# A change to a kernel

A Trainium2 kernel in raw Bass. Each change is traced through the code before it is run; then its result is given, and at the end why.

## The inputs

From the reference program:

~~~python
kernel_name = 'mk_xattn_ffn_d2_seqx_r8_838e70'
~~~

The reference program's inputs, by name, type and shape:

~~~text
x: float32 [128, 64, 128]
ctx_1024: float32 [128, 64, 128]
L0_xattn_igate_w: float32 [8, 384]
L0_xattn_igate_b: float32 [8]
L0_xattn_fgate_w: float32 [8, 384]
L0_xattn_fgate_b: float32 [8]
L0_xattn_ln_scale: float32 [128]
L0_ffn_router_w: float32 [8, 128]
L0_ffn_experts_bias: float32 [8]
L0_ffn_w1: float32 [8, 128, 256]
L0_ffn_w3: float32 [8, 128, 256]
L0_ffn_w2: float32 [8, 256, 128]
L0_ffn_sw1: float32 [1, 128, 256]
L0_ffn_sw3: float32 [1, 128, 256]
L0_ffn_sw2: float32 [1, 256, 128]
L1_xattn_Wq: float32 [128, 128]
L1_xattn_bq: float32 [128]
L1_xattn_Wk: float32 [128, 128]
L1_xattn_bk: float32 [128]
L1_xattn_Wv: float32 [128, 128]
L1_xattn_bv: float32 [128]
L1_xattn_Wp: float32 [128, 128]
L1_xattn_bp: float32 [128]
L1_ffn_w1: float32 [8, 128, 352]
L1_ffn_w3: float32 [8, 128, 352]
L1_ffn_w2: float32 [8, 352, 128]
~~~

## The kernel

This version passes the check below. Parts that the changes do not touch are left out, as marked.

~~~python
from contextlib import ExitStack
import numpy as np
import concourse.bass as bass
from concourse import mybir
F32 = mybir.dt.float32
BF16 = mybir.dt.bfloat16
F16 = mybir.dt.float16
U32 = mybir.dt.uint32
ACT = mybir.ActivationFunctionType
ALU = mybir.AluOpType
AX = mybir.AxisListType
B, S, D = 128, 64, 128
TOKENS = B * S
P = 128
TILES = 4
GROUP = TILES * P
GB = GROUP // S
GROUPS = TOKENS // GROUP
PAIRS = B // 2
LN_EPS = 1e-5
# ... lines 21 to 31 left out
E0, HID0 = 8, 256
# ... lines 33 to 42 left out
ONE = 1
SLOT_TILES = 2 * TOKENS // GROUP + E0 - 1
REGION = TOKENS + GROUP
# ... lines 46 to 49 left out
class Steps:
    def __init__(self, eng, sem):
        self.eng, self.sem, self.base, self.n = eng, sem, 0, 0
# ... lines 53 to 58 left out
class Semaphores:
    def __init__(self):
        self.rooms, self.named = {}, {}
    def clear(self, sp, phase):
        for sem in self.named[phase]:
# ... lines 64 to 66 left out
class Room:
    def __init__(self, nc, ctx, sems, phase):
        self.nc, self.ctx, self.phase, self.all_sems, self.from_zero = nc, ctx, phase, [], []
        self.sems = sems.rooms.setdefault(phase, ExitStack())
        sems.named[phase] = self.all_sems
    def sb(self, name, shape, dt=F32):
        return self.ctx.enter_context(self.nc.sbuf_tensor(f"{self.phase}_{name}", shape, dt))
    def ps(self, name, shape):
        return self.ctx.enter_context(self.nc.psum_tensor(f"{self.phase}_{name}", shape, F32))
    def sem(self, name):
        self.all_sems.append(self.sems.enter_context(self.nc.semaphore(f"{self.phase}_{name}")))
        return self.all_sems[-1]
    def pool_dma_sem(self, name):
        sem = self.sem(name)
        self.from_zero.append(sem)
        return sem
    def start_at_one(self, sp):
        for sem in self.all_sems:
            if sem not in self.from_zero:
                sp.sem_inc(sem, ONE)
    def sem2(self, name):
        return [self.sem(f"{name}{k}") for k in range(2)]
# ... lines 89 to 92 left out
class SplitWeights:
    def __init__(self, nc, ctx, sems):
        r = self.room = Room(nc, ctx, sems, "split")
        N = UNITS0 * HID0
        self.names = ("w1", "w3", "w2")
        self.table = r.sb("table", [P, UNITS0, 6, HID0], F16)
        self.hi, self.lo = ([self.table[:, :, 2 * w + part, :] for w in range(3)] for part in range(2))
        self.tops, self.top = r.sb("tops", [P, 3]), r.sb("top", [P, 2])
        self.one, self.scales = r.sb("one", [1, 2]), r.sb("scales", [1, 4])
        self.ones, self.all, self.square = r.sb("ones", [1, P]), r.sb("all", [P, 4]), r.sb("square", [P, 1])
        self.unscale, self.to_hidden, self.y_unscale = (r.sb(n, [P, 1]) for n in ("unscale", "to_hidden", "y_unscale"))
        self.half, self.minus_half = r.sb("half", [P, 1]), r.sb("minus_half", [P, 1])
        self.ident = r.sb("ident", [P, P])
        self.loaded, self.step = r.sem("loaded"), r.sem("step")
        self.fed = r.sem("fed")
# ... lines 108 to 110 left out
    def load(self, sp, a):
        sp.dma_start(self.ident[:, :], a["ident"]).then_inc(self.loaded, 16)
        for w, name in enumerate(self.names):
            sp.dma_start(self.raw[w][:, :], a[name].rearrange("d e f -> d (e f)")).then_inc(self.loaded, 16)
# ... lines 115 to 159 left out
class HeadBuffers:
    def __init__(self, nc, ctx, sems):
        r = self.room = Room(nc, ctx, sems, "heads")
        self.vheads = [r.sb(f"vheads{k}", [P, GB, HP1, 2, VW1]) for k in range(3)]
# ... lines 164 to 171 left out
class LayerNorm:
    def __init__(self, r):
        self.sums = [r.sb(f"sums{k}", [P, TILES, 6]) for k in range(2)]
        self.mv = [r.sb(f"mv{k}", [P, TILES, 2]) for k in range(2)]
        self.rstd = [r.sb(f"rstd{k}", [P, TILES]) for k in range(2)]
        self.shifted = [r.sb(f"shifted{k}", [P, TILES]) for k in range(2)]
        self.power = r.sb("power", [P, TILES])
        self.shifted_done, self.sums_done = r.sem("shifted_done"), r.sem("sums_done")
        self.var_done, self.rstd_done = r.sem("var_done"), r.sem("rstd_done")
    def statistics(self, v, n, k, x):
        for t in range(TILES):
            ins = v.bn_stats(self.sums[k][:, t, :], x[:, t, :])
        ins.then_inc(self.sums_done, 1)
        v.wait_ge(self.sums_done, ONE + n + 1)
        apart(v)
        for t in range(TILES):
            ins = v.bn_aggr(self.mv[k][:, t, :], self.sums[k][:, t, :])
        ins.then_inc(self.var_done, 1)
    def apply(self, v, n, k, x, y):
        v.wait_ge(self.rstd_done, ONE + n + 1)
        for t in range(TILES):
            ins = v.tensor_scalar(y[:, t, :], x[:, t, :], self.mv[k][:, t, 0:1], self.rstd[k][:, t:t + 1],
                                  ALU.subtract, ALU.mult)
        return ins
    def power_const(self, pool):
        pool.memset(self.power[:, :], -0.5).then_inc(self.shifted_done, 1)
    def root(self, pool, n, k):
        pool.wait_ge(self.var_done, ONE + n + 1)
        pool.wait_ge(self.rstd_done, ONE + n)
        apart(pool)
        pool.tensor_scalar(self.shifted[k][:, :], self.mv[k][:, :, 1], LN_EPS, None, ALU.add).then_inc(self.shifted_done, 1)
        pool.wait_ge(self.shifted_done, ONE + n + 2)
        pool.tensor_tensor(self.rstd[k][:, :], self.shifted[k][:, :], self.power[:, :], ALU.pow).then_inc(self.rstd_done, 1)
    def roots(self, pool, groups):
        self.power_const(pool)
        with pool.Fori(0, groups // 2) as j:
            for k in range(2):
                self.root(pool, 2 * j + k, k)
# ... lines 210 to 231 left out
def whole(t):
    return t[(slice(None),) * len(t.shape)]
def tiles_of(dram, g):
    return dram[bass.ds(g * GROUP, GROUP), :].rearrange("(t p) d -> p t d", p=P)
class Early:
    def __init__(self, nc, ctx):
        buf = lambda name, shape: ctx.enter_context(nc.sbuf_tensor(f"early_{name}", shape, F32))
        self.xnT, self.ctxT = buf("xnT", [D, TOKENS]), buf("ctxT", [D, TOKENS])
        self.floor = buf("floor", [P, PAIRS, H0])
def phase_gates(nc, sems, a, s, res, early, heads, split):
    with ExitStack() as ctx:
        r = Room(nc, ctx, sems, "gates")
        ident = r.sb("ident", [P, P])
        wq, wk, wv, wkv = (r.sb(n, [D, 2 * H0]) for n in ("wq", "wk", "wv", "wkv"))
        bias = r.sb("bias", [2 * H0, 1])
        xn = [r.sb(f"xn{k}", [P, TILES, D]) for k in range(2)]
        rows = [r.sb(f"rows{k}", [2 * H0, GROUP]) for k in range(2)]
        ln = LayerNorm(r)
        psT = [r.ps(f"psT{k}", [P, GROUP]) for k in range(2)]
        psG = [r.ps(f"psG{k}", [P, GROUP]) for k in range(2)]
        const_in, blank = r.sem("const_in"), r.sem("blank")
        x_in, ctx_in = [r.sem(f"x_in{g}") for g in range(GROUPS)], [r.sem(f"ctx_in{g}") for g in range(GROUPS)]
        xn_done, turned, summed = r.sem("xn_done"), r.sem("turned"), r.sem("summed")
        xnT_done, rows_done, rows_stored = r.sem("xnT_done"), r.sem("rows_done"), r.sem2("rows_stored")
        consts = ((ident, "ident"), (wq, "gate_wq"), (wk, "gate_wk"), (wv, "gate_wv"), (bias, "gate_b"))
# ... lines 257 to 259 left out
        def group(g):
            return slice(g * TILES, (g + 1) * TILES)
        @block.sync
        def _(sp):
            r.start_at_one(sp)
            split.room.start_at_one(sp)
            def load_x(g):
                sp.dma_start(res.x[:, group(g), :], a["x"][tokens(g), :].rearrange("(t p) d -> p t d", p=P)).then_inc(x_in[g], 16)
            load_x(0)
            for dst, src in consts:
                sp.dma_start(dst[:, :], a[src]).then_inc(const_in, 16)
            load_x(1)
            for g in range(GROUPS):
                sp.dma_start(early.ctxT[:, tokens(g)], a["ctxT"][:, tokens(g)]).then_inc(ctx_in[g], 16)
# ... lines 274 to 283 left out
        def _(v):
            def statistics(g):
                v.wait_ge(x_in[g], ONE + 16)
                ln.statistics(v, g, g % 2, res.x[:, group(g), :])
            def normalise(g):
                if g >= 2:
                    v.wait_ge(turned, ONE + g - 1)
                ln.apply(v, g, g % 2, res.x[:, group(g), :], xn[g % 2]).then_inc(xn_done, 1)
            statistics(0)
            v.wait_ge(const_in, ONE + 16 * len(consts))
            v.tensor_tensor(wkv[:, :], wk[:, :], wv[:, :], ALU.add).then_inc(const_in, 1)
# ... lines 295 to 300 left out
        def _(pe):
            def turn(g):
                pe.wait_ge(xn_done, ONE + g + 1)
# ... lines 304 to 308 left out
            pe.wait_ge(const_in, ONE + 16 * len(consts) + 1)
            turn(0)
            for g in range(GROUPS):
# ... lines 312 to 318 left out
                pe.matmul(psG[g % 2][0:2 * H0, :], wq[:, :], early.xnT[:, tokens(g)], start=False, stop=True).then_inc(summed, 1)
        @block.scalar
        def _(act):
            def xnT_out(g):
                act.wait_ge(turned, ONE + g + 1)
                act.activation(early.xnT[:, tokens(g)], psT[g % 2][:, :], ACT.Copy).then_inc(xnT_done, 1)
            act.wait_ge(const_in, ONE + 16 * len(consts))
            xnT_out(0)
            for g in range(GROUPS):
# ... lines 328 to 332 left out
                act.activation(rows[g % 2][:, :], psG[g % 2][0:2 * H0, :], ACT.Identity, bias=bias[:, 0:1]).then_inc(rows_done, 1)
# ... lines 334 to 338 left out
def phase_decay(nc, sems, a, s, split, early):
    N = H0 * S
    with ExitStack() as ctx:
        r = Room(nc, ctx, sems, "decay")
        ident = r.sb("ident", [P, P])
# ... lines 344 to 352 left out
        gates_in, const_in = r.sem("gates_in"), r.sem("const_in")
# ... lines 354 to 358 left out
        def _(sp):
            sems.clear(sp, "gates")
            r.start_at_one(sp)
            sp.dma_start(gates[:, :], s["gates"].rearrange("b h t -> b (h t)")).then_inc(gates_in, 16)
            sp.dma_start(keep[:, :], a["scan_keep"]).then_inc(const_in, 16)
            sp.dma_start(drop[:, :], a["scan_drop"]).then_inc(const_in, 16)
            sp.dma_start(ident[:, :], a["ident"]).then_inc(const_in, 16)
# ... lines 366 to 372 left out
        def _(v):
            step = Steps(v, dve_step)
            v.wait_ge(gates_in, ONE + 16)
            v.scalar_tensor_tensor(out=t1[:, :], in0=fg, scalar=-1.0, in1=fg, op0=ALU.mult, op1=ALU.max).then_inc(dve_done, 1)
            v.wait_ge(act_step, ONE + 1)
            v.tensor_scalar(t3[:, :], t2[:, :], 1.0, None, ALU.add).then_inc(dve_done, 1)
            v.wait_ge(const_in, ONE + 48)
# ... lines 380 to 383 left out
            def part(whole, parts, n, done):
                v.tensor_copy(parts[:, n, :], whole[:, :]).then_inc(done, 1)
# ... lines 386 to 393 left out
            v.tensor_tensor(neg_max[:, :], neg_peak[:, :], cs[:, :], ALU.subtract).then_inc(dve_done, 1)
# ... lines 395 to 400 left out
        def _(act):
# ... lines 402 to 412 left out
            act.activation(early.floor[:, :, :], psE[:, :].rearrange("p (h i) -> p i h", h=H0), ACT.Exp)
            split.prepare_scalar(act)
            act.wait_ge(a_stored, ONE + 16 * 2 * NSPLIT)
        @block.tensor
        def _(pe):
            pe.wait_ge(const_in, ONE + 48)
            pe.wait_ge(dve_done, ONE + 3)
            for h in range(H0):
                for b2 in range(2):
                    ins = pe.matmul(psE[b2 * S:(b2 + 1) * S, h * PAIRS:(h + 1) * PAIRS], neg_max[:, h * S:(h + 1) * S],
# ... lines 423 to 429 stand in the diff
        ln_scale, qmask, kmask = r.sb("ln_scale", [P, D]), r.sb("qmask", [D, HP0]), r.sb("kmask", [D, 2])
        vmask = r.sb("vmask", [P, 2])
        keys = [r.sb(f"keys{k}", [D, GB, 2, S]) for k in range(2)]
# ... lines 433 to 442 left out
        ln = LayerNorm(r)
# ... lines 444 to 447 left out
        const_in, blank = r.sem("const_in"), r.sem("blank")
        a_in, m_in, packed_in = r.sem2("a_in"), r.sem2("m_in"), r.sem2("packed_in")
        queries_done, keys_done, vals_done = r.sem("queries"), r.sem("keys"), r.sem("vals")
# ... lines 451 to 456 stand in the diff
        def group(g):
            return slice(g * TILES, (g + 1) * TILES)
        @block.sync
# ... lines 460 to 465 stand in the diff
            for dst, src in ((qmask, "qmask0"), (kmask, "kmask0"), (vmask, "vmask0"), (ln_scale, "ln_scale")):
                sp.dma_start(dst[:, :], a[src]).then_inc(const_in, 16)
            def load_values(g):
# ... lines 469 to 479 left out
            sp.wait_ge(const_in, ONE + 16 * 8)
            for g in range(GROUPS):
# ... lines 482 to 487 stand in the diff
                pool.wait_ge(const_in, ONE + 16 * 8)
                for k in range(2):
# ... lines 490 to 492 left out
            def build(g):
# ... lines 494 to 496 left out
                for n in range(2):
                    ins = pool.tensor_scalar(vals[g % 2][:, :, n, 0:DH0], packed[g % 2][:, :, :], vmask[:, n:n + 1], None, ALU.mult)
                ins.then_inc(vals_done, 1)
            def begin(g):
                k = g % 2
                ln.root(pool, g, k)
                if g >= 2:
                    pool.wait_ge(y_done, ONE + g - 1)
                pool.tensor_scalar(minus[k][:, :], ln.mv[k][:, :, 0], -1.0, None, ALU.mult).then_inc(minus_done, 1)
                pool.wait_ge(minus_done, ONE + g + 1)
                pool.wait_ge(ln.rstd_done, ONE + g + 1)
                pool.tensor_tensor(start[k][:, :], minus[k][:, :], ln.rstd[k][:, :], ALU.mult).then_inc(start_done, 1)
            def finish(g):
                k = g % 2
                pool.wait_ge(y_done, ONE + g + 1)
                pool.tensor_tensor(y[k][:, :, :], y[k][:, :, :], ln_scale[:, :].unsqueeze(1).to_broadcast([P, TILES, D]),
                                   ALU.mult).then_inc(ys_done, 1)
                pool.wait_ge(ys_done, ONE + g + 1)
                pool.tensor_tensor(res.x[:, group(g), :], res.x[:, group(g), :], y[k][:, :, :], ALU.add).then_inc(tail_done, 1)
# ... lines 516 to 567 left out
        def _(act):
# ... lines 569 to 589 left out
            def normalise(g):
# ... lines 591 to 593 left out
                if g >= 2:
                    act.wait_ge(tail_done, ONE + g - 1)
# ... lines 596 to 599 left out
            act.wait_ge(const_in, ONE + 16 * 8)
# ... lines 601 to 619 left out
        def _(v):
            steps = Steps(v, norm_step)
            def weigh(g, i):
# ... lines 623 to 627 left out
                v.scalar_tensor_tensor(out=cT[c][:, :], in0=psS[c][:, :], scalar=float(DH0) ** -0.5,
                                       in1=decay[c][:, :], op0=ALU.mult, op1=ALU.mult).then_inc(cT_done, 1)
            def divide(g):
# ... lines 631 to 635 left out
                least = [early.floor[:, g * TILES + 2 * i:g * TILES + 2 * i + 2, :] for i in range(2)]
                for i in range(2):
                    ins = v.scalar_tensor_tensor(out=norm[:, halves[i], :], in0=sums[i], scalar=-1.0,
                                                 in1=least[i], op0=ALU.mult, op1=ALU.max)
# ... lines 640 to 643 left out
                steps(v.tensor_scalar(norm[:, :, :], norm[:, :, :], CELL_EPS, None, ALU.add))
# ... lines 645 to 647 left out
                for i in range(2):
                    iv = inv[:, halves[i], :].rearrange("p t h -> p (t h)").unsqueeze(2).to_broadcast([P, 2 * H0, DH0])
                    ins = v.tensor_tensor(h[k][:, halves[i], :].rearrange("p t (h w) -> p (t h) w", h=H0),
                                          flat[i][:, :, 0:DH0], iv, ALU.mult)
# ... lines 652 to 657 stand in the diff
                if g:
# ... lines 659 to 687 stand in the diff
        shift, moved = r.sb("shift", [P, E0]), r.sb("moved", [P, GROUPS * TILES, 2])
        either = [r.sb(f"either{k}", [P, TILES, E0], BF16) for k in range(2)]
        before_ = [r.sb(f"before{k}", [P, E0], BF16) for k in range(2)]
# ... lines 691 to 694 left out
        count, full = r.sb("count", [P, E0]), r.sb("full", [P, E0, GROUPS])
        tiles, ends = r.sb("tiles", [P, E0]), r.sb("ends", [P, E0])
        past, past_tiles = r.sb("past", [P, SLOT_TILES, E0]), r.sb("past_tiles", [P, SLOT_TILES, E0])
# ... lines 698 to 704 stand in the diff
        h_lo = [[r.sb(f"h_lo{u}{c}", [P, GROUP], F16) for c in range(CH0)] for u in range(3)]
        wt = [r.sb(f"wt{k}", [P, 6, HID0], F16) for k in range(NW)]
        xs = [r.sb(f"xs{k}", [P, TILES, D]) for k in range(NB)]
        y = [r.sb(f"y{k}", [P, TILES, D]) for k in range(3)]
        psT, psR, psK = r.ps("psT", [P, GROUP]), r.ps("psR", [P, 512]), r.ps("psK", [P, 512])
# ... lines 710 to 716 stand in the diff
        scattered = [r.pool_dma_sem(f"scattered{q}") for q in range(4)]
        up_done, silu_done, h_done = r.sem("up"), r.sem("silu"), r.sem2("h")
        hi_done, lo_done, y_done, added = r.sem2("hi"), r.sem2("lo"), r.sem("y"), r.sem("added")
# ... lines 720 to 736 stand in the diff
            for e in range(E0):
                tail = sp.value_load(tails[0:1, e:e + 1], min_val=0, max_val=E0 * REGION - GROUP)
                sp.dma_start(s["xs"][bass.ds(tail, GROUP), :].rearrange("(p t) d -> p t d", p=P), y[0][:, :, :]).then_inc(tails_in, 16)
# ... lines 740 to 743 left out
            def load(j):
                b, u = j % NB, GROUPS + j
                row = sp.value_load(rows[0:1, j:j + 1], min_val=0, max_val=E0 * REGION)
                if j >= NB:
                    sp.wait_ge(turned, ONE + u - NB + 1)
                sp.dma_start(xs[b][:, :, :], s["xs"][bass.ds(row, GROUP), :].rearrange(
                    "(p t) d -> p t d", p=P)).then_inc(xs_in[b], 16)
# ... lines 751 to 756 left out
            for j in range(SLOT_TILES):
                if j + 4 < SLOT_TILES:
                    load(j + 4)
                store(j)
            for b in range(3):
                sp.wait_ge(y_out[b], ONE + 16 * len(range(b, SLOT_TILES, 3)))
        @block.gpsimd
        def _(pool):
            def scatter(g):
                pool.wait_ge(placed, ONE + g + 1)
                for t in range(TILES):
                    for n in range(2):
                        at = res.row[:, g * TILES + t, n:n + 1]
                        pool.indirect_dma_start(out=s["xs"], out_offset=bass.IndirectOffsetOnAxis(ap=at, axis=0),
                                                in_=xn[g % 4][:, t, :], in_offset=None).then_inc(scattered[g % 4], 16)
            def low_part(u):
                for c in range(CH0):
# ... lines 774 to 786 stand in the diff
        @block.tensor
        def _(pe):
            def turn(u):
                j = u - GROUPS
                if j < 0:
                    pe.wait_ge(xn_done, ONE + u + 1)
# ... lines 793 to 795 left out
                for t in range(TILES):
                    src = xn[u % 4] if j < 0 else xs[j % NB]
                    ins = pe.transpose(psT[:, t * P:(t + 1) * P], src[:, t, :], ident[:, :])
# ... lines 799 to 815 left out
            def total():
                pe.wait_ge(either_done, ONE + GROUPS + 1)
                pe.wait_ge(placed, ONE + GROUPS)
                pe.matmul(psK[:, 0:E0], every[:, :], before_[GROUPS % 2][:, :], start=True, stop=True).then_inc(counted, 1)
# ... lines 820 to 828 left out
            def up(u):
                pe.wait_ge(x_lo_done, ONE + u + 1)
                if u >= GROUPS:
                    pe.wait_ge(w_done, ONE + u - GROUPS + 1)
# ... lines 833 to 839 left out
            def down(u):
# ... lines 841 to 843 left out
                for t in range(TILES):
                    cols = slice(t * P, (t + 1) * P)
                    for c in range(CH0):
                        hi, lo = h_hi[u % 3][c][:, cols], h_lo[u % 3][c][:, cols]
                        pe.matmul(psY[:, t, :], hi, down_weights(u, 0, c), start=(c == 0), stop=False)
# ... lines 849 to 855 stand in the diff
                if g + 1 < GROUPS:
                    turn(g + 1)
                up(g)
# ... lines 859 to 876 left out
        def _(act):
# ... lines 878 to 886 left out
            def gate(u, c):
                act.wait_ge(up_done, ONE + CH0 * u + c + 1)
                act.wait_ge(h_done[c], ONE + u)
                act.activation(act_g[c][:, :], psG[c][:, :], ACT.Silu, scale=sw.unscale[:, 0:1]).then_inc(silu_done, 1)
# ... lines 891 to 914 left out
                gate(u, 1)
                high_part(u, 0)
            high_part(UNITS - 1, 1)
# ... lines 918 to 929 stand in the diff
                                       op0=ALU.mult, op1=ALU.subtract).then_inc(x_lo_done, 1)
            def choose(g):
                k = g % 2
                v.wait_ge(routed, ONE + g + 1)
                step(v.tensor_tensor(logits[:, :, :], psR[:, 0:T4].rearrange("p (t e) -> p t e", t=TILES),
                                     bias[:, :].unsqueeze(1).to_broadcast([P, TILES, E0]), ALU.add))
# ... lines 936 to 938 left out
                v.tensor_tensor(gap[:, group(g)], top[:, :, 0], top[:, :, 1], ALU.subtract).then_inc(gap_done, 1)
# ... lines 940 to 943 left out
                step(v.tensor_tensor(chosen[:, group(g), :, :], wheref[:, :, :].unsqueeze(3).to_broadcast([P, TILES, 2, E0]),
                                     iota[:, :].unsqueeze(1).unsqueeze(1).to_broadcast([P, TILES, 2, E0]), ALU.is_equal))
                if g >= 2:
                    v.wait_ge(counted, ONE + g - 1)
                v.tensor_tensor(either[k][:, :, :], chosen[:, group(g), 0, :], chosen[:, group(g), 1, :], ALU.add).then_inc(either_done, 1)
# ... lines 949 to 955 left out
            def place_(g):
# ... lines 957 to 963 left out
                v.tensor_copy(res.row[:, group(g), :], place[:, group(g), :]).then_inc(placed, 1)
            def gated(u, c):
# ... lines 966 to 968 left out
                v.scalar_tensor_tensor(out=hid[u % 2][c][:, :], in0=psU[c][:, :], scalar=sw.to_hidden[:, 0:1],
                                       in1=act_g[c][:, :], op0=ALU.mult, op1=ALU.mult).then_inc(h_done[c], 1)
            def low_part(u):
                for c in range(CH0):
                    v.wait_ge(hi_done[c], ONE + u + 1)
                    v.tensor_tensor(h_lo[u % 3][c][:, :], hid[u % 2][c][:, :], h_hi[u % 3][c][:, :],
                                    ALU.subtract).then_inc(lo_done[c], 1)
            def add(g):
                v.wait_ge(y_done, ONE + g + 1)
                v.scalar_tensor_tensor(out=res.x[:, group(g), :], in0=psY[:, :, :], scalar=sw.y_unscale[:, 0:1],
                                       in1=res.x[:, group(g), :], op0=ALU.mult, op1=ALU.add).then_inc(added, 1)
            def y_out_(u):
# ... lines 981 to 984 left out
                v.tensor_scalar(y[j % 3][:, :, :], psY[:, :, :], sw.y_unscale[:, 0:1], None, ALU.mult).then_inc(added, 1)
            def weights_of(j):
                owner_of = v.value_load(owners[0:1, j:j + 1], min_val=0, max_val=E0)
                v.tensor_copy(wt[j % NW][:, :, :], sw.table[:, bass.ds(owner_of, 1), :, :].rearrange(
                    "p e w h -> p (e w) h")).then_inc(w_done, 1)
            def map_tiles():
                v.wait_ge(counted, ONE + GROUPS + 1)
                step(v.tensor_copy(count[:, :], psK[:, 0:E0]))
                v.tensor_tensor(tails[:, :], count[:, :], region8[:, :], ALU.add).then_inc(tails_done, 1)
# ... lines 994 to 1002 left out
                step(v.tensor_reduce(begun[:, :], past_tiles[:, :, :], AX.X, ALU.add))
                step(v.tensor_tensor(offset[:, :], order[:, :], begun[:, :], ALU.subtract))
                step(v.tensor_scalar(offset[:, :], offset[:, :], float(GROUP), None, ALU.mult))
                step(v.scalar_tensor_tensor(out=first_row[:, :], in0=owner[:, :], scalar=float(REGION), in1=offset[:, :],
                                            op0=ALU.mult, op1=ALU.add))
                v.tensor_copy(owners[:, :], owner[:, :])
                v.tensor_scalar(rows[:, :], first_row[:, :], float(E0 * REGION), None, ALU.min).then_inc(map_done, 1)
                step(v.tensor_tensor(shift[:, :], ends[:, :], tiles[:, :], ALU.subtract))
                step(v.scalar_tensor_tensor(out=shift[:, :], in0=shift[:, :], scalar=float(GROUP), in1=region8[:, :],
                                            op0=ALU.mult, op1=ALU.subtract))
                step(v.tensor_tensor(chosen[:, :, :, :].rearrange("p g n e -> p (g n) e"),
                                     chosen[:, :, :, :].rearrange("p g n e -> p (g n) e"),
                                     shift[:, :].unsqueeze(1).to_broadcast([P, GROUPS * TILES * 2, E0]), ALU.mult))
                step(v.tensor_reduce(moved[:, :, :], chosen[:, :, :, :], AX.X, ALU.add))
                step(v.tensor_tensor(res.slot[:, :, :], place[:, :, :], moved[:, :, :], ALU.add))
            def shares():
                v.wait_ge(tanh_done, ONE + 1)
# ... lines 1020 to 1032 stand in the diff
                    low_x(g + 1)
                gated(g, 0)
# ... lines 1035 to 1042 stand in the diff
                    step(ins)
                    choose(g + 1)
                else:
                    ins.then_inc(either_done, 1)
                low_part(g)
                if g >= 2:
                    add(g - 2)
            map_tiles()
            add(GROUPS - 2)
            add(GROUPS - 1)
# ... lines 1053 to 1069 left out
def phase_attention(nc, sems, a, s, hb, res, ffn):
    HN, HM, HR = 2, 4, 2
    RH = D // HR
    with ExitStack() as ctx:
        r = Room(nc, ctx, sems, "attn")
        ident, identb = r.sb("ident", [P, P]), r.sb("identb", [P, P], BF16)
# ... lines 1076 to 1078 left out
        qbias, kbias, bias = r.sb("qbias", [D, HN]), r.sb("kbias", [D, HM]), r.sb("bias", [P, D])
# ... lines 1080 to 1082 left out
        xn, xnT = r.sb("xn", [P, TILES, D]), r.sb("xnT", [D, GROUP])
        ln = LayerNorm(r)
# ... lines 1085 to 1097 left out
        const_in, const_step = r.sem("const_in"), r.sem("const_step")
        ctx_in, stored = [r.sem(f"ctx_in{n}") for n in range(len(CTX_PARTS) - 1)], r.sem2("stored")
        picks_in = [r.pool_dma_sem(f"picks_in{k}") for k in range(2)]
        sum_step, x_done, xn_done, xb_done = r.sem("sum_step"), r.sem("x"), r.sem("xn"), r.sem("xb")
# ... lines 1102 to 1108 left out
        consts = tuple((t, a[n]) for t, n in (
# ... lines 1110 to 1113 left out
        def group(g):
            return slice(g * TILES, (g + 1) * TILES)
# ... lines 1116 to 1118 left out
        def _(sp):
            r.start_at_one(sp)
            ffn.room.start_at_one(sp)
            def load(n):
                part = slice(CTX_PARTS[n] * GROUP, CTX_PARTS[n + 1] * GROUP)
                sp.dma_start(ctxT[:, part], a["ctxT"][:, part]).then_inc(ctx_in[n], 16)
# ... lines 1125 to 1128 left out
            for dst, src in consts:
                sp.dma_start(whole(dst), src).then_inc(const_in, 16)
            for n in range(1, len(CTX_PARTS) - 1):
                load(n)
            for g in range(GROUPS):
                store(g)
                if g == GROUPS // 2:
                    sp.dma_start(ffn.ident[:, :], a["ident"]).then_inc(ffn.const_in, 16)
# ... lines 1137 to 1144 left out
        def _(pool):
# ... lines 1146 to 1153 left out
            def add_bias(g):
                pool.wait_ge(xn_done, ONE + g + 1)
                pool.tensor_tensor(res.x[:, group(g), :], res.x[:, group(g), :], bias[:, :].unsqueeze(1).to_broadcast([P, TILES, D]),
                                   ALU.add).then_inc(xb_done, 1)
# ... lines 1158 to 1171 left out
        def _(pe):
# ... lines 1173 to 1176 left out
            def turn(g):
                pe.wait_ge(xn_done, ONE + g + 1)
# ... lines 1179 to 1251 left out
            pe.wait_ge(const_in, ONE + 16 * len(consts))
# ... lines 1253 to 1291 left out
        def _(act):
            def k_out(g):
# ... lines 1294 to 1296 left out
                for m in range(HM):
                    ins = act.activation(keys[g % 3][:, :, m, :], psF[:, :].rearrange("p (b t) -> p b t", b=GB), ACT.Identity,
                                         bias=kbias[:, m:m + 1], scale=kmask[:, m:m + 1])
# ... lines 1300 to 1303 left out
            def q_out(g):
# ... lines 1305 to 1307 left out
                for n in range(HN):
                    ins = act.activation(queries[g % 3][:, :, n, :], psF[:, :].rearrange("p (b t) -> p b t", b=GB), ACT.Identity,
                                         bias=qbias[:, n:n + 1], scale=qmask[:, n:n + 1])
# ... lines 1311 to 1351 left out
        def _(v):
# ... lines 1353 to 1364 left out
            def statistics(g):
                v.wait_ge(x_done, ONE + g + 1)
                ln.statistics(v, g, g % 2, res.x[:, group(g), :])
# ... lines 1368 to 1387 left out
            def heads_out(g, i):
# ... lines 1389 to 1395 left out
                v.tensor_tensor(heads[:, i, :].rearrange("p (h w) -> p h w", w=DH1), o[:, :, 0:DH1],
                                inv[i % 2][:, :].unsqueeze(2).to_broadcast([P, H1, DH1]), ALU.mult).then_inc(heads_done, 1)
            def out_(g):
# ... lines 1399 to 1402 left out
                v.tensor_tensor(out[g % 2][:, :, :], psB[:, :].rearrange("p (t d) -> p t d", t=TILES), res.x[:, group(g), :],
                                ALU.add).then_inc(out_done, 1)
            v.wait_ge(const_in, ONE + 16 * len(consts))
            for n in range(HN):
                v.tensor_tensor(qbias[:, n:n + 1], bq[:, :], qmask[:, n:n + 1], ALU.mult).then_inc(const_step, 1)
            for m in range(HM):
                v.tensor_tensor(kbias[:, m:m + 1], bk[:, :], kmask[:, m:m + 1], ALU.mult).then_inc(const_step, 1)
            v.wait_ge(const_step, ONE + 7)
            v.tensor_tensor(bias[:, :], psB[:, 0:D], bp[:, :], ALU.add).then_inc(const_step, 1)
# ... lines 1412 to 1454 left out
class Ffn:
    def __init__(self, nc, ctx, sems):
        NC = len(CHUNKS1)
        r = self.room = Room(nc, ctx, sems, "ffn")
        self.ident = r.sb("ident", [P, P])
        self.w1 = [r.sb(f"w1{w}", [D, FF1]) for w in range(3)]
        self.w3 = [r.sb(f"w3{w}", [D, FF1]) for w in range(3)]
        self.w2 = [r.sb(f"w2{w}", [P, NC, D]) for w in range(3)]
        self.x = [r.sb(f"x{q}", [P, TILES, D]) for q in range(4)]
        self.xn = r.sb("xn", [P, TILES, D])
        self.ln = LayerNorm(r)
        self.const_in, self.w_in, self.x_in = r.sem("const_in"), [r.sem(f"w_in{w}") for w in range(3)], [r.sem(f"x_in{q}") for q in range(4)]
        self.xn_done, self.turned, self.xnT_done = r.sem("xn"), r.sem("turned"), r.sem("xnT")
        self.up_done, self.silu_done, self.h_done = r.sem("up"), r.sem("silu"), r.sem("h")
        self.y_done, self.out_done, self.stored = r.sem("y"), r.sem("out"), r.sem2("stored")
    def load(self, sp, s, p):
        for h in range(2):
            sp.dma_start(self.x[p % 4][h * S:(h + 1) * S, :, :], unit_rows(s["x3"], p, h)).then_inc(self.x_in[p % 4], 16)
    def load_weights(self, sp, a, e):
        w = e % 3
        for dst, src in ((self.w1, "f1"), (self.w3, "f3")):
            sp.dma_start(dst[w][:, :], a[src][e]).then_inc(self.w_in[w], 16)
        sp.dma_start(self.w2[w][:, :, :], a["f2"][e]).then_inc(self.w_in[w], 16)
    def statistics(self, v, p):
        v.wait_ge(self.x_in[p % 4], ONE + 32 * (p // 4 + 1))
        self.ln.statistics(v, p, p % 2, self.x[p % 4])
    def normalise(self, v, p):
        if p:
            v.wait_ge(self.turned, ONE + p)
        self.ln.apply(v, p, p % 2, self.x[p % 4], self.xn).then_inc(self.xn_done, 1)
def phase_ffn(nc, sems, a, s, early, x3_stored):
    UNITS = 2 * E1
    NC = len(CHUNKS1)
    with ExitStack() as ctx:
        r = Room(nc, ctx, sems, "ffn_rest")
        ln, w1, w3, w2, x, xn = early.ln, early.w1, early.w3, early.w2, early.x, early.xn
# ... lines 1491 to 1527 left out
        def _(pe):
            def turn(p):
                pe.wait_ge(early.xn_done, ONE + p + 1)
# ... lines 1531 to 1533 left out
                ins.then_inc(early.turned, 1)
# ... lines 1535 to 1550 left out
            pe.wait_ge(early.const_in, ONE + 16)
            turn(0)
            for p in range(UNITS):
                e = FFN_ORDER[p] // 2
                pe.wait_ge(early.w_in[e % 3], ONE + 48 * (e // 3 + 1))
# ... lines 1556 to 1565 left out
        def _(act):
            def xnT_out(p):
                act.wait_ge(early.turned, ONE + p + 1)
# ... lines 1569 to 1585 left out
        def _(v):
            def gated(p, c):
# ... lines 1588 to 1591 left out
                v.tensor_tensor(hT[p % 2][c][0:m, :], act_g[c][0:m, :], psU[c][0:m, :], ALU.mult).then_inc(h_done, 1)
            def out_(p):
# ... lines 1594 to 1596 left out
                v.tensor_tensor(out[p % 2][:, :, :], psY[:, :, :], x[p % 4][:, :, :], ALU.add).then_inc(out_done, 1)
            for p in range(UNITS):
# ... lines 1599 to 1605 left out
                if p + 2 < UNITS:
                    early.statistics(v, p + 2)
            out_(UNITS - 1)
SCRATCH = {
# ... lines 1610 to 1613 left out
    "ys": ([SLOT_TILES * GROUP, D], F32),
    "x3": ([TOKENS, D], F32),
}
def build(nc, a, out):
    s = {n: nc.dram_tensor(f"scratch_{n}", shape, dt).ap() for n, (shape, dt) in SCRATCH.items()}
    s["out"] = out
    sems = Semaphores()
    with ExitStack() as shared:
        res = Routing(nc, shared)
# ... lines 1623 to 1628 stand in the diff
                    split.hold_raw(raw)
# ... lines 1630 to 1638 stand in the diff
    for phase in list(sems.rooms):
        sems.free(phase)
def bf16_bits(constant):
    return (constant.view(np.uint32) >> 16).astype(np.uint16)
def layouts(i):
    i = {n: np.asarray(v) for n, v in i.items()}
    ctx = i["ctx_1024"].reshape(TOKENS, D)
# ... lines 1646 to 1648 left out
    units = lambda w, sw: np.concatenate([i[w], i[sw]], 0)
    values = ctx.reshape(B, S, HP0, 2, DH0).transpose(3, 1, 0, 2, 4)
# ... lines 1651 to 1668 left out
    return {
# ... lines 1670 to 1688 left out
        "region": rows(np.tile(np.arange(E0, dtype=np.float32) * REGION, TILES)),
# ... lines 1690 to 1716 left out
~~~

## The check

Each version is built for the chip and then run in the instruction-level simulator with its race detector on. The run must end, and the outputs must be finite and agree with the reference within bounds. A version can fail by a data race, a semaphore race, a deadlock, NaN or inf, wrong values, a read of memory that it has not written, or a refusal by the build. The simulator fills memory that was never written with NaN and refuses most reads of bytes that still belong to an earlier tile.

## Change 1, to the kernel above

~~~diff
--- before.py
+++ after.py
@@ -423,7 +423,7 @@
                                     ident[:, b2::2], start=True, stop=True)
             ins.then_inc(turned, 1)
             split.prepare_tensor(pe, psW)
-def phase_mlstm(nc, sems, a, s, early, res):
+def phase_mlstm(nc, sems, a, s, early, res, front):
     N = H0 * S
     with ExitStack() as ctx:
         r = Room(nc, ctx, sems, "mlstm")
@@ -451,6 +451,7 @@
         arg_done, qk_done, decay_done, cT_done = r.sem("arg"), r.sem("qk"), r.sem("decay"), r.sem("cT")
         values_done, norm_step, h_done = r.sem("values"), r.sem("norm_step"), r.sem("h")
         minus_done, start_done, y_done, ys_done, tail_done = r.sem("minus"), r.sem("start"), r.sem("y"), r.sem("ys"), r.sem("tail")
+        next_sums, next_step = r.sb("next_sums", [P, TILES, 6]), r.sem("next_step")
         block = ctx.enter_context(nc.Block())
         def tokens(g):
             return slice(g * GROUP, (g + 1) * GROUP)
@@ -460,6 +461,7 @@
         def _(sp):
             sems.clear(sp, "decay")
             r.start_at_one(sp)
+            front.room.start_at_one(sp)
             for k in range(2):
                 sp.dma_start(dk[k][:, :], a["decay_keys"].bitcast(BF16)).then_inc(const_in, 16)
                 sp.dma_start(dq[k][:, :, :], a["decay_queries"].bitcast(BF16)).then_inc(const_in, 16)
@@ -482,6 +484,8 @@
                 load_decay(g)
                 if g >= 2:
                     load_values(g)
+                if g == 2:
+                    front.load(sp)
         @block.gpsimd
         def _(pool):
             def ones():
@@ -652,6 +656,16 @@
                 ins.then_inc(h_done, 1)
                 v.wait_ge(h_done, ONE + g + 1)
                 ln.statistics(v, g, k, h[k])
+            def next_statistics(g):
+                v.wait_ge(tail_done, ONE + g + 1)
+                v.wait_ge(next_step, ONE + 2 * g)
+                for t in range(TILES):
+                    ins = v.bn_stats(next_sums[:, t, :], res.x[:, g * TILES + t, :])
+                ins.then_inc(next_step, 1)
+                v.wait_ge(next_step, ONE + 2 * g + 1)
+                for t in range(TILES):
+                    ins = v.bn_aggr(res.mv[:, g * TILES + t, :], next_sums[:, t, :])
+                ins.then_inc(next_step, 1)
             for g in range(GROUPS):
                 weigh(g, 0)
                 weigh(g, 1)
@@ -659,29 +673,49 @@
                     divide(g - 1)
                 weigh(g, 2)
                 weigh(g, 3)
+                if g >= 3:
+                    next_statistics(g - 3)
             divide(GROUPS - 1)
+            for g in range(GROUPS - 3, GROUPS):
+                next_statistics(g)
+class MoeInputs:
+    def __init__(self, nc, ctx, sems, a):
+        r = self.room = Room(nc, ctx, sems, "moe_in")
+        self.ident = r.sb("ident", [P, P])
+        self.router, self.bias, self.iota = r.sb("router", [D, E0]), r.sb("bias", [P, E0]), r.sb("iota", [P, E0])
+        self.earlier, self.every = r.sb("earlier", [P, P], BF16), r.sb("every", [P, P], BF16)
+        self.region, self.region8 = r.sb("region", [P, TILES * E0]), r.sb("region8", [P, E0])
+        self.steps512 = r.sb("steps512", [P, GROUPS])
+        self.order, self.ones8 = r.sb("order", [P, SLOT_TILES]), r.sb("ones8", [P, E0])
+        self.loaded = r.sem("loaded")
+        self.consts = ((self.ident, a["ident"]), (self.router, a["router"]), (self.bias, a["router_b"]), (self.iota, a["iota"]),
+                       (self.earlier, a["earlier"].bitcast(BF16)), (self.every, a["every"].bitcast(BF16)),
+                       (self.region, a["region"]), (self.region8, a["region8"]), (self.steps512, a["steps512"]),
+                       (self.order, a["order"]), (self.ones8, a["ones8"]))
+    def load(self, sp):
+        for dst, src in self.consts:
+            sp.dma_start(whole(dst), src).then_inc(self.loaded, 16)
 class Routing:
     def __init__(self, nc, ctx):
         self.x = ctx.enter_context(nc.sbuf_tensor("res_x", [P, GROUPS * TILES, D], F32))
         self.row = ctx.enter_context(nc.sbuf_tensor("res_row", [P, GROUPS * TILES, 2], U32))
         self.slot = ctx.enter_context(nc.sbuf_tensor("res_slot", [P, GROUPS * TILES, 2], U32))
         self.cw = ctx.enter_context(nc.sbuf_tensor("res_cw", [P, GROUPS * TILES, 2], F32))
-def phase_moe(nc, sems, a, s, sw, res):
+        self.mv = ctx.enter_context(nc.sbuf_tensor("res_mv", [P, GROUPS * TILES, 2], F32))
+def phase_moe(nc, sems, a, s, sw, res, front):
     T4 = TILES * E0
     UNITS = GROUPS + SLOT_TILES
     NB, NW = 5, 4
     with ExitStack() as ctx:
         r = Room(nc, ctx, sems, "moe")
-        ident = r.sb("ident", [P, P])
-        router, bias, iota = r.sb("router", [D, E0]), r.sb("bias", [P, E0]), r.sb("iota", [P, E0])
-        earlier, every = r.sb("earlier", [P, P], BF16), r.sb("every", [P, P], BF16)
-        region, steps512 = r.sb("region", [P, T4]), r.sb("steps512", [P, GROUPS])
-        order, ones8 = r.sb("order", [P, SLOT_TILES]), r.sb("ones8", [P, E0])
+        ident, router, bias, iota, earlier, every = front.ident, front.router, front.bias, front.iota, front.earlier, front.every
+        region, region8, steps512, order, ones8 = front.region, front.region8, front.steps512, front.order, front.ones8
         xn = [r.sb(f"xn{k}", [P, TILES, D]) for k in range(4)]
         xnT = [r.sb(f"xnT{k}", [D, GROUP]) for k in range(2)]
         x_hi = [r.sb(f"x_hi{k}", [D, GROUP], F16) for k in range(2)]
         x_lo = [r.sb(f"x_lo{k}", [D, GROUP], F16) for k in range(2)]
-        ln = LayerNorm(r)
+        shifted, power, rstd = (r.sb(n, [P, GROUPS * TILES]) for n in ("shifted", "power", "rstd"))
+        root_step, rstd_done = r.sem("root_step"), r.sem("rstd")
         logits, top = r.sb("logits", [P, TILES, E0]), r.sb("top", [P, TILES, 8])
         where, wheref = r.sb("where", [P, TILES, 8], U32), r.sb("wheref", [P, TILES, 2])
         chosen = r.sb("chosen", [P, GROUPS * TILES, 2, E0])
@@ -698,7 +732,7 @@
         owner, begun = r.sb("owner", [P, SLOT_TILES]), r.sb("begun", [P, SLOT_TILES])
         offset, first_row = r.sb("offset", [P, SLOT_TILES]), r.sb("first_row", [P, SLOT_TILES])
         rows, owners = r.sb("rows", [P, SLOT_TILES], U32), r.sb("owners", [P, SLOT_TILES], U32)
-        tails, region8 = r.sb("tails", [P, E0], U32), r.sb("region8", [P, E0])
+        tails = r.sb("tails", [P, E0], U32)
         act_g = [r.sb(f"act_g{c}", [P, GROUP]) for c in range(CH0)]
         hid = [[r.sb(f"hid{u}{c}", [P, GROUP]) for c in range(CH0)] for u in range(2)]
         h_hi = [[r.sb(f"h_hi{u}{c}", [P, GROUP], F16) for c in range(CH0)] for u in range(3)]
@@ -710,7 +744,7 @@
         psG = [r.ps(f"psG{c}", [P, GROUP]) for c in range(CH0)]
         psU = [r.ps(f"psU{c}", [P, GROUP]) for c in range(CH0)]
         psY = r.ps("psY", [P, TILES, D])
-        const_in, w_done = r.sem("const_in"), r.sem("w")
+        w_done = r.sem("w")
         blank_done, tails_done, tails_in = r.sem("blank"), r.sem("tails"), r.sem("tails_in")
         xn_done, turned, x_hi_done, x_lo_done = r.sem("xn"), r.sem("turned"), r.sem("x_hi"), r.sem("x_lo")
         routed, either_done, counted, placed = r.sem("routed"), r.sem("either"), r.sem("counted"), r.sem("placed")
@@ -720,17 +754,12 @@
         front_step, gap_done, tanh_done, map_done = r.sem("front_step"), r.sem("gap"), r.sem("tanh"), r.sem("map")
         xs_in = [r.sem(f"xs_in{k}") for k in range(NB)]
         y_out = [r.sem(f"y_out{k}") for k in range(3)]
-        consts = ((ident, a["ident"]), (router, a["router"]), (bias, a["router_b"]), (iota, a["iota"]),
-                  (earlier, a["earlier"].bitcast(BF16)), (every, a["every"].bitcast(BF16)), (region, a["region"]),
-                  (region8, a["region8"]), (steps512, a["steps512"]), (order, a["order"]), (ones8, a["ones8"]))
         block = ctx.enter_context(nc.Block())
         def group(g):
             return slice(g * TILES, (g + 1) * TILES)
         @block.sync
         def _(sp):
             r.start_at_one(sp)
-            for dst, src in consts:
-                sp.dma_start(whole(dst), src).then_inc(const_in, 16)
             sp.wait_ge(blank_done, ONE + 1)
             sp.dma_start(s["xs"][E0 * REGION:SLOT_ROWS, :].rearrange("(p t) d -> p t d", p=P), y[0][:, :, :]).then_inc(tails_in, 16)
             sp.wait_ge(tails_done, ONE + 1)
@@ -774,13 +803,12 @@
                     pool.wait_ge(hi_done[c], ONE + u + 1)
                     pool.tensor_tensor(h_lo[u % 3][c][:, :], hid[u % 2][c][:, :], h_hi[u % 3][c][:, :],
                                        ALU.subtract).then_inc(lo_done[c], 1)
+            pool.memset(power[:, :], -0.5).then_inc(root_step, 1)
+            pool.tensor_scalar(shifted[:, :], res.mv[:, :, 1], LN_EPS, None, ALU.add).then_inc(root_step, 1)
+            pool.wait_ge(root_step, ONE + 2)
+            pool.tensor_tensor(rstd[:, :], shifted[:, :], power[:, :], ALU.pow).then_inc(rstd_done, 1)
             pool.memset(y[0][:, :, :], 0.0).then_inc(blank_done, 1)
-            ln.power_const(pool)
-            for g in range(3):
-                ln.root(pool, g, g % 2)
             for g in range(GROUPS):
-                if g + 3 < GROUPS:
-                    ln.root(pool, g + 3, (g + 3) % 2)
                 scatter(g)
             for u in range(GROUPS, UNITS):
                 low_part(u)
@@ -849,7 +877,7 @@
                         pe.matmul(psY[:, t, :], hi, down_weights(u, 1, c), start=False, stop=False)
                         ins = pe.matmul(psY[:, t, :], lo, down_weights(u, 0, c), start=False, stop=(c == CH0 - 1))
                 ins.then_inc(y_done, 1)
-            pe.wait_ge(const_in, ONE + 16 * len(consts))
+            pe.wait_ge(front.loaded, ONE + 16 * len(front.consts))
             turn(0)
             route(0)
             for g in range(GROUPS):
@@ -918,12 +946,14 @@
         @block.vector
         def _(v):
             step = Steps(v, front_step)
-            def statistics(g):
-                ln.statistics(v, g, g % 2, res.x[:, group(g), :])
             def normalise(g):
                 if g >= 4:
                     v.wait_ge(scattered[g % 4], 16 * 2 * TILES * (g // 4))
-                ln.apply(v, g, g % 2, res.x[:, group(g), :], xn[g % 4]).then_inc(xn_done, 1)
+                for t in range(TILES):
+                    i = g * TILES + t
+                    ins = v.tensor_scalar(xn[g % 4][:, t, :], res.x[:, i, :], res.mv[:, i, 0:1], rstd[:, i:i + 1],
+                                          ALU.subtract, ALU.mult)
+                ins.then_inc(xn_done, 1)
             def low_x(u):
                 v.wait_ge(x_hi_done, ONE + u + 1)
                 v.scalar_tensor_tensor(out=x_lo[u % 2][:, :], in0=psT[:, :], scalar=X_SCALE, in1=x_hi[u % 2][:, :],
@@ -1020,13 +1050,11 @@
                 v.tensor_scalar(res.cw[:, :, 0], tanh[:, :], 0.5, 0.5, ALU.mult, ALU.add)
                 step(v.tensor_scalar(res.cw[:, :, 1], tanh[:, :], -0.5, 0.5, ALU.mult, ALU.add))
             step(v.memset(before_[0][:, :], 0.0))
-            statistics(0)
+            v.wait_ge(rstd_done, ONE + 1)
             normalise(0)
-            statistics(1)
             normalise(1)
-            statistics(2)
             low_x(0)
-            v.wait_ge(const_in, ONE + 16 * len(consts))
+            v.wait_ge(front.loaded, ONE + 16 * len(front.consts))
             choose(0)
             for g in range(GROUPS):
                 if g + 1 < GROUPS:
@@ -1035,8 +1063,6 @@
                 gated(g, 1)
                 if g + 2 < GROUPS:
                     normalise(g + 2)
-                if g + 3 < GROUPS:
-                    statistics(g + 3)
                 place_(g)
                 ins = carry(g)
                 if g + 1 < GROUPS:
@@ -1623,6 +1649,7 @@
         heads = HeadBuffers(nc, shared, sems)
         with ExitStack() as weights:
             split = SplitWeights(nc, weights, sems)
+            front = MoeInputs(nc, weights, sems, a)
             with ExitStack() as start:
                 early = Early(nc, start)
                 with ExitStack() as raw:
@@ -1630,9 +1657,9 @@
                     phase_gates(nc, sems, a, s, res, early, heads, split)
                     phase_decay(nc, sems, a, s, split, early)
                     sems.free("gates")
-                phase_mlstm(nc, sems, a, s, early, res)
+                phase_mlstm(nc, sems, a, s, early, res, front)
                 sems.free("decay")
-            phase_moe(nc, sems, a, s, split, res)
+            phase_moe(nc, sems, a, s, split, res, front)
         ffn = Ffn(nc, shared, sems)
         x3_stored = phase_attention(nc, sems, a, s, heads, res, ffn)
         phase_ffn(nc, sems, a, s, ffn, x3_stored)
~~~

### Trace

**1. Inventory of the diff.**
- `phase_mlstm` gains the argument `front`, buffer `next_sums` [128, 4, 6] and semaphore `next_step`.
- The sync stream of mlstm gains `front.room.start_at_one(sp)`, and `front.load(sp)` at g == 2.
- The vector stream of mlstm gains `next_statistics(g)`, which reads `res.x` and writes `res.mv`. It is called for g-3 inside the loop and for 13, 14, 15 after it.
- New class `MoeInputs` holds eleven constants and the semaphore `loaded`. It is allocated in the `weights` stack.
- `Routing` gains `mv` [128, 64, 2].
- `phase_moe` loses its own constants, `const_in`, the constant loads and `LayerNorm`. It gains `shifted`, `power`, `rstd` [128, 64], `root_step` and `rstd_done`.
- The Pool stream of moe computes all roots at once. PE and vector wait on `front.loaded`. `normalise` reads `res.mv` and `rstd`. The calls to `statistics` go.

**2. Names.** Is any removed name still used? `region8`, `order`, `ones8`, `steps512`, `iota` and `bias` are rebound from `front`. `T4` stays defined. `const_in` in moe had three users: the sync loads, PE and vector. All three are edited. `ln` in moe was used by Pool and vector, and every use appears in the diff. `TILES * E0` equals `T4` = 32, so the shape of `region` is unchanged.

**3. Semaphore `next_step`.** It is created through `r.sem` before the block, so `r.start_at_one(sp)` brings it to 1.
- g = 0: the first wait is for 1, which only the sync increment can give. The last `bn_stats` brings 2, the wait is for `ONE + 1` = 2, and the last `bn_aggr` brings 3.
- g = 1: waits for 3, then 4, leaving 5.
- g = 15: waits for 31, then 32, leaving 33.

The one `next_sums` buffer is rewritten only after the previous `bn_aggr` has counted, so write-after-read is covered. The read after write is covered by `v.wait_ge(next_step, ONE + 2 * g + 1)`. That is the explicit wait the Trainium skill's Vector page asks for, since it says the pipeline drain alone does not make such a read safe.

**4. The missing `apart(v)`.** `LayerNorm.statistics` has `apart(v)` between its wait and its `bn_aggr`; `next_statistics` does not. The body of `apart` is left out. Other reads follow a wait without it: `apply` after `rstd_done`, and Pool `finish` after `y_done`. The data order rests on the semaphore of step 3. What `apart` adds cannot be decided from the printed lines, so a small doubt stays.

**5. Ordering on `res.x` in mlstm.** `finish(g)` on Pool writes `res.x` for the group and increments `tail_done`. `next_statistics(g)` waits for `ONE + g + 1`, one increment per finish. At g = 0 the wait is for 2, at g = 15 for 17. No printed line writes that group again until `add` in moe.

**6. Can the new wait deadlock?** At vector iteration g, after `weigh(g, 3)`, vector waits for `finish(g - 3)`. At g = 3 that is `finish(0)`. Vector has by then run `divide(0)`, `divide(1)` and `divide(2)`, so `var_done` has been raised for groups 0 to 2. `begin(0)` needs `var_done` of group 0. Scalar's `normalise(0)` follows it, and `finish(0)` needs `y_done` = 2.

Does Pool or Scalar hold something ahead of it that needs `weigh(4, ...)`? Their loops are left out. The two-deep `h`, `minus`, `start` and `y` bound the lag: `begin(g)` waits for `y_done` of g-1's count, and Scalar's `normalise(g)` waits for `tail_done` at `ONE + g - 1`, meaning `finish(g - 2)`. A lag of three therefore sits behind the existing pipeline.

At g = 10, `finish(7)` needs `divide(7)`, which ran in iteration 8. At the end, `divide(15)` precedes the waits for 15, 16 and 17, so `finish(15)` has its input. No cycle appears in the printed lines.

**7. `front.loaded`.** Sync gives 1 in mlstm, then eleven loads give 176. PE and vector in moe wait for 1 + 16 * 11 = 177, the full total, so no partial DMA completion can meet it. Sync's increments precede the loads on its queue. No `sems.clear` names `moe_in`. Only PE's and vector's `const_in` waits guarded the constants before, and both are replaced one for one. `turn(0)` and `choose(0)` still follow their waits. PE's `every`, `earlier` and `router` reads come after its wait too.

**8. Lifetime of the front buffers.** They are entered into `weights` after `split` and before `start`, so they outlive `early`, mlstm and moe, and close with `weights` before `Ffn` is allocated. Nothing reuses their bytes while the loads are in flight across the phase boundary.

**9. `root_step` and `rstd_done`.** The sync start gives 1, memset gives 1, and `tensor_scalar` gives 1. `pool.wait_ge(root_step, ONE + 2)` is 3, needing all three whatever their order. This also separates the two Pool writers from the pow. `rstd_done` needs 2: one from sync and one from pow. Vector waits for it once, before `normalise(0)`, which covers all sixteen groups because `rstd` is written whole. All operands are in SBUF, so Pool may touch them. Shapes are [128, 64] throughout; `res.mv[:, :, 1]` is a stride-2 read.

**10. `res.mv` across the phase.** Vector's last `bn_aggr` in mlstm increments `next_step` to 33, yet nobody waits for 33. Can Pool in moe read group 15 early? Between the two lies the end of one `nc.Block()` and the start of the next. The earlier code already leans on that boundary: `phase_decay` begins with `sems.clear(sp, "gates")`, which is safe only when every engine has finished with gates. The old moe `statistics(0)` likewise read Pool's `res.x` with no semaphore. The boundary thus orders this read as well, and all 64 columns are written: four for each of sixteen groups.

**11. `normalise` in moe.** The wait on `scattered[g % 4]` for g >= 4 is kept. At g = 4 it waits for 128 = 16 * 8. `add(g - 2)` changes group g-2 while `normalise(g + 2)` reads group g+2, so no input is altered after its statistics were taken. `xn_done` is still raised once per group.

**12. Pool order in moe.** `memset(y[0])` and `blank_done` now follow the pow. Sync merely waits longer. Pool no longer waits on vector before `scatter(0)` except through `placed`, so a dependency has gone, none added.

**13. Space and counts.** The gates, decay and mlstm phases grow by 1532 bytes of constants and 512 of `mv`, plus 96 for `next_sums` in mlstm. Moe trades 336 bytes of `LayerNorm` for 768 and gains `mv`. The total cannot be formed because decay and mlstm buffers are left out. Semaphores grow by two in mlstm, and moe drops five for two.

**14. Weighing.** No fault was followed to a failure. The riskiest new access is Pool's read of `res.mv` at the start of moe, closed by the `nc.Block()` boundary that `sems.clear(sp, "gates")` already relies on. Remaining doubts are the unseen `apart` and about 2 KiB of extra space in the early phases. The forecast is a pass.

Verdict before the run: it passes the check (chance of passing: 80 in 100).

### Result

The version passed the check.

## Why change 1 passed

A near version failed with a semaphore race:

~~~text
SemaphoreRace: Pool (I-4672) waits for semaphore $188 moe_const_in >= 17, which can be met by SP (I-3841) (incremented it to 1), SP (I-3876) (incremented it to 17) and also by SP (I-3841) (incremented it to 1), SP (I-3881) (incremented it to 97): on hardware the wait may pass after either.
~~~

From that version to this one (the hunks that bear on the fault; 10 others are left out):

~~~diff
--- before.py
+++ after.py
@@ -676,4 +679,21 @@
             for g in range(GROUPS - 3, GROUPS):
                 next_statistics(g)
+class MoeInputs:
+    def __init__(self, nc, ctx, sems, a):
+        r = self.room = Room(nc, ctx, sems, "moe_in")
+        self.ident = r.sb("ident", [P, P])
+        self.router, self.bias, self.iota = r.sb("router", [D, E0]), r.sb("bias", [P, E0]), r.sb("iota", [P, E0])
+        self.earlier, self.every = r.sb("earlier", [P, P], BF16), r.sb("every", [P, P], BF16)
+        self.region, self.region8 = r.sb("region", [P, TILES * E0]), r.sb("region8", [P, E0])
+        self.steps512 = r.sb("steps512", [P, GROUPS])
+        self.order, self.ones8 = r.sb("order", [P, SLOT_TILES]), r.sb("ones8", [P, E0])
+        self.loaded = r.sem("loaded")
+        self.consts = ((self.ident, a["ident"]), (self.router, a["router"]), (self.bias, a["router_b"]), (self.iota, a["iota"]),
+                       (self.earlier, a["earlier"].bitcast(BF16)), (self.every, a["every"].bitcast(BF16)),
+                       (self.region, a["region"]), (self.region8, a["region8"]), (self.steps512, a["steps512"]),
+                       (self.order, a["order"]), (self.ones8, a["ones8"]))
+    def load(self, sp):
+        for dst, src in self.consts:
+            sp.dma_start(whole(dst), src).then_inc(self.loaded, 16)
 class Routing:
     def __init__(self, nc, ctx):
@@ -747,6 +761,4 @@
         def _(sp):
             r.start_at_one(sp)
-            for dst, src in consts:
-                sp.dma_start(whole(dst), src).then_inc(const_in, 16)
             sp.wait_ge(blank_done, ONE + 1)
             sp.dma_start(s["xs"][E0 * REGION:SLOT_ROWS, :].rearrange("(p t) d -> p t d", p=P), y[0][:, :, :]).then_inc(tails_in, 16)
@@ -792,5 +804,4 @@
                     pool.tensor_tensor(h_lo[u % 3][c][:, :], hid[u % 2][c][:, :], h_hi[u % 3][c][:, :],
                                        ALU.subtract).then_inc(lo_done[c], 1)
-            pool.wait_ge(const_in, ONE + 16)
             pool.memset(power[:, :], -0.5).then_inc(root_step, 1)
             pool.tensor_scalar(shifted[:, :], res.mv[:, :, 1], LN_EPS, None, ALU.add).then_inc(root_step, 1)
@@ -867,5 +878,5 @@
                         ins = pe.matmul(psY[:, t, :], lo, down_weights(u, 0, c), start=False, stop=(c == CH0 - 1))
                 ins.then_inc(y_done, 1)
-            pe.wait_ge(const_in, ONE + 16 * len(consts))
+            pe.wait_ge(front.loaded, ONE + 16 * len(front.consts))
             turn(0)
             route(0)
@@ -1044,5 +1055,5 @@
             normalise(1)
             low_x(0)
-            v.wait_ge(const_in, ONE + 16 * len(consts))
+            v.wait_ge(front.loaded, ONE + 16 * len(front.consts))
             choose(0)
             for g in range(GROUPS):
~~~

The easiest place to break was a shared load semaphore. Eleven constant loads each add 16 to one semaphore, so a wait below the full total does not say which loads landed.

The near version had `pool.wait_ge(const_in, ONE + 16)` on Pool ahead of the roots, while sync issued `sp.dma_start(whole(dst), src).then_inc(const_in, 16)` eleven times. The message names that wait: `moe_const_in >= 17` can be met by SP (I-3876), bringing 17, or after SP (I-3881), bringing 97 = 1 + 6 × 16. For DMA loads on one semaphore, a load the wait did not count must be ordered after the wait or after the loads that the wait counted. The DMA page agrees that DMAs sharing a semaphore can fill each other's counts.

This version has no such wait. The loads now count on `front.loaded`, and the only printed waits on it are `pe.wait_ge(front.loaded, ONE + 16 * len(front.consts))` and the same line on vector: 1 + 176 = 177, which all eleven loads are needed to reach. Pool's roots read `res.mv` and `power` and none of the constants, so they need no such wait. Those reads are held by the phase's block boundary and by `pool.wait_ge(root_step, ONE + 2)`. No race was reported there.

The trace in hindsight. The forecast was right. Step 7 decided it: 1 + 16 × 11 = 177 is the full total, so no partial completion can meet the wait. The near version's message shows exactly the partial wait that this excludes. Step 9 covers the other Pool wait, 1 + 1 + 1 = 3.

Step 6 words one wait loosely: `pool.wait_ge(y_done, ONE + g - 1)` in `begin(g)` is met once group g-2 has been counted, not group g-1. Its conclusion stands. Recounted: `next_step` ends at 33, constants take 1532 bytes, `LayerNorm` 336, and the three root buffers 768.

Step 4 (`apart`), step 6 (the left-out Pool and Scalar loops), step 10 (the block boundary) and step 13 (space) rested on unprinted lines or an inference. The pass settles them for the build and the simulator: no deadlock, no race on `res.mv`, enough space. What the missing `apart` means on a chip is not run.

To carry over. When several DMA loads count on one semaphore, check that every wait on it counts all the loads except those ordered after the wait or after the loads that it counts. A wait for "the first one" can be met by any load that is not so ordered.
